# A change to a kernel

A Trainium2 kernel in Tile for eight cores. Each change is traced through the code before it is run; then its result is given, and at the end why.

## The inputs

From the reference program:

~~~python
kernel_name = 'mk_xattn_ffn_d1_seqx_r2_866993'
~~~

The reference program's inputs, by name, type and shape, before any split over the cores:

~~~text
x: bfloat16 [8, 512, 512]
ctx_1024: bfloat16 [8, 77, 512]
L0_xattn_Wq: bfloat16 [512, 512]
L0_xattn_bq: bfloat16 [512]
L0_xattn_Wk: bfloat16 [512, 512]
L0_xattn_bk: bfloat16 [512]
L0_xattn_Wv: bfloat16 [512, 512]
L0_xattn_bv: bfloat16 [512]
L0_ffn_W_qkv: bfloat16 [512, 1536]
L0_ffn_b_qkv: bfloat16 [1536]
L0_ffn_W_gate: bfloat16 [512, 8]
L0_ffn_b_gate: bfloat16 [8]
L0_ffn_W_experts: bfloat16 [8, 512, 512]
L0_ffn_b_experts: bfloat16 [8, 512]
~~~

## The kernel

This version passes the check below. Lines that stand in the diff are not repeated here, as marked.

~~~python
import concourse.bass as bass
from concourse import mybir
from concourse.libnrt import (
    PhysicalAddress,
    get_dma_mask_from_physical,
    logical_to_physical_core_id,
)
from concourse.masks import make_identity
BF = mybir.dt.bfloat16
F32 = mybir.dt.float32
ACT = mybir.ActivationFunctionType
OP = mybir.AluOpType
AX = mybir.AxisListType
ENG = mybir.EngineType
GROUP = [list(range(8))]
CORES = ("core_a", "core_b", "hbm")
D, S, E, H, NE = 512, 512, 77, 16, 8
# ... lines 18 to 23 stand in the diff
    x_d = ins["x"][0]
    ext_d = ins["ctx_1024"][0]
    def wt(ap):
        return ap.rearrange("(t p) f -> p t f", p=128)
    with (
        tc.sbuf_pool(name="const", bufs=1) as cst,
        tc.sbuf_pool(name="wts", bufs=1) as wp,
        tc.sbuf_pool(name="act", bufs=1) as ap_,
        tc.sbuf_pool(name="work", bufs=2) as wk,
        tc.sbuf_pool(name="es", bufs=3) as esp,
    ):
        x = ap_.tile([128, 4, D], BF, name="x")
        xr = wt(x_d)
        for t in range(4):
            (nc.sync if t % 2 == 0 else nc.scalar).dma_start(out=x[:, t, :], in_=xr[:, t, :])
        wq = wp.tile([128, 4, D], BF, name="wq")
        wkk = wp.tile([128, 4, D], BF, name="wkk")
        ext = wp.tile([E, D], BF, name="ext")
        wv = wp.tile([128, 4, D], BF, name="wv")
        wqkv = wp.tile([128, 4, 3 * D], BF, name="wqkv")
        wg = wp.tile([128, 4, NE], BF, name="wg")
        we = wp.tile([128, NE, 4, D], BF, name="we")
        rows = wp.tile([12, 128], BF, name="rows")
        bvb = cst.tile([128, D], BF, name="bvb")
        bv2b = cst.tile([128, D], BF, name="bv2b")
        bgb = cst.tile([128, NE], BF, name="bgb")
        bex = cst.tile([NE, D], BF, name="bex")
        nc.scalar.dma_start(out=wkk[:], in_=wt(ins["L0_xattn_Wk"][:, :]))
        nc.sync.dma_start(out=wq[:], in_=wt(ins["L0_xattn_Wq"][:, :]))
        nc.sync.dma_start(out=ext[:], in_=ext_d)
        nc.sync.dma_start(out=rows[0:4, :], in_=ins["L0_xattn_bq"][:].rearrange("(a b) -> a b", b=128))
        nc.sync.dma_start(out=rows[4:12, :], in_=ins["L0_ffn_b_qkv"][0 : 2 * D].rearrange("(a b) -> a b", b=128))
        nc.sync.dma_start(out=bvb[:], in_=ins["L0_xattn_bv"][:].partition_broadcast(128))
        nc.sync.dma_start(out=wv[:], in_=wt(ins["L0_xattn_Wv"][:, :]))
        nc.sync.dma_start(out=wg[:], in_=wt(ins["L0_ffn_W_gate"][:, :]))
        nc.sync.dma_start(out=bgb[:], in_=ins["L0_ffn_b_gate"][:].partition_broadcast(128))
        wqkv_d = wt(ins["L0_ffn_W_qkv"][:, :])
        for j in (2, 0, 1):
            nc.sync.dma_start(out=wqkv[:, :, j * D : (j + 1) * D], in_=wqkv_d[:, :, j * D : (j + 1) * D])
        nc.sync.dma_start(out=bv2b[:], in_=ins["L0_ffn_b_qkv"][2 * D : 3 * D].partition_broadcast(128))
# ... lines 64 to 270 stand in the diff
                        nc.tensor.matmul(
                            sc[:, j, :], k2T[32 * j : 32 * j + 32, g, kt * 128 : (kt + 1) * 128],
                            q2T[32 * j : 32 * j + 32, g, :], start=True, stop=True,
# ... lines 274 to 326 stand in the diff
~~~

## The check

Each version is built for the chip and then run in the instruction-level simulator with its race detector on. The run must end, and the outputs must be finite and agree with the reference within bounds. A version can fail by a data race, a semaphore race, a deadlock, NaN or inf, wrong values, a read of memory that it has not written, or a refusal by the build. The simulator fills memory that was never written with NaN and refuses most reads of bytes that still belong to an earlier tile. Tile gives a tile its slot at its first write; tiles of one tag take their slots in the order in which the code first writes them, while other ready work may be reordered; a deadlock over slots is found when the kernel is built. The race detector takes semaphore waits and drains, with what follows from them, as order. Queue order serves between TensorE's matmuls and transposes, except in the row-tile case below; on another engine it does not order a compute instruction's write after an earlier compute instruction's read, whatever the distance. It also counts as data races, when nothing orders them, two engines on one PSUM bank and 32-partition quadrant, reads included; two matmuls from different row tiles of one tiling mode into one bank and quadrant; and two Pool instructions in which different Q7 cores both read or both write the same 16 partitions, the cores being counted from each operand's start partition. A wait on an engine's compute instruction covers its earlier compute instructions. Most reads of SBUF or PSUM bytes last written under another tensor's name are refused, padding included.

## Change 1, to the kernel above

~~~diff
--- before.py
+++ after.py
@@ -18,6 +18,34 @@
 EPS = 1e-5
 def input_shard_spec():
     return {"x": (CORES, None, None), "ctx_1024": (CORES, None, None)}
+BOUND = 60.0
+def fallback(tc, nc, psum, wk, att, q2T, k2T, vaug, blk, ident, scale):
+    qm = wk.tile([128, 128], BF, name="fqm", bufs=1)
+    mx = wk.tile([128, 1], F32, name="fmx", bufs=1)
+    pr = wk.tile([128, S], BF, name="fpr", bufs=1)
+    pT = wk.tile([128, 4, 128], BF, name="fpT", bufs=1)
+    ri = wk.tile([128, 1], F32, name="fri", bufs=1)
+    with tc.For_i(0, 4, 1) as qt, tc.For_i(0, 4, 1) as g:
+        for j in range(4):
+            sc = psum.tile([128, S], F32, name="fsc", tag="sc")
+            tp = psum.tile([128, 4, 128], BF, name="ftp", tag="po0")
+            po = psum.tile([128, 33], F32, name="fpo", tag="po1")
+            nc.vector.tensor_scalar(qm[:], q2T[:, bass.ds(g, 1), bass.ds(qt * 128, 128)].squeeze(1), blk[:, j : j + 1], None, OP.mult)
+            nc.tensor.matmul(sc[:], qm[:], k2T[:, bass.ds(g, 1), :].squeeze(1), start=True, stop=True)
+            nc.vector.tensor_reduce(mx[:], sc[:], axis=AX.X, op=OP.max)
+            nc.vector.tensor_scalar(mx[:], mx[:], -scale, None, OP.mult)
+            nc.scalar.activation(pr[:], sc[:], ACT.Exp, bias=mx[:], scale=scale)
+            for kt in range(4):
+                nc.tensor.transpose(tp[:, kt, :], pr[:, kt * 128 : (kt + 1) * 128], ident[:])
+            nc.vector.tensor_copy(pT[:], tp[:])
+            for kt in range(4):
+                nc.tensor.matmul(
+                    po[:], pT[:, kt, :], vaug[:, kt, bass.ds(g * 4 + j, 1), :].squeeze(1), start=(kt == 0), stop=(kt == 3)
+                )
+            nc.vector.reciprocal(ri[:], po[:, 32:33])
+            nc.vector.tensor_scalar(
+                att[:, bass.ds(qt, 1), bass.ds(g * 128 + j * 32, 32)].squeeze(1), po[:, 0:32], ri[:], None, OP.mult
+            )
 def kernel(tc, ins, outs):
     nc = tc.nc
     out = outs[0]
@@ -64,207 +92,375 @@
         nc.sync.dma_start(out=bex[:], in_=ins["L0_ffn_b_experts"][:, :])
         for e in range(NE):
             nc.sync.dma_start(out=we[:, e], in_=wt(ins["L0_ffn_W_experts"][e]))
+        zt = cst.tile([128, S], BF, name="zt")
+        nc.vector.memset(zt[:], 0.0)
+        epst = cst.tile([128, 1], F32, name="epst")
+        nc.vector.memset(epst[:], EPS)
         ident = cst.tile([128, 128], BF, name="ident")
         make_identity(nc, ident[:])
-        epst = cst.tile([128, 1], F32, name="epst")
-        nc.vector.memset(epst[:], EPS)
         iota8 = cst.tile([128, NE], F32, name="iota8")
         nc.gpsimd.iota(iota8[:], pattern=[[1, NE]], base=0, channel_multiplier=0, allow_small_or_imprecise_dtypes=True)
+        blk = cst.tile([128, 4], F32, name="blk")
+        nc.gpsimd.memset(blk[:], 1.0)
+        nc.gpsimd.affine_select(
+            out=blk[:], in_=blk[:], pattern=[[-32, 4]], base=0, channel_multiplier=1, compare_op=OP.is_ge, fill=0.0
+        )
+        nc.gpsimd.affine_select(
+            out=blk[:], in_=blk[:], pattern=[[32, 4]], base=31, channel_multiplier=-1, compare_op=OP.is_ge, fill=0.0
+        )
+        ones = cst.tile([128, 1], F32, name="ones")
+        nc.gpsimd.memset(ones[:], 1.0)
         vaug = ap_.tile([128, 4, H, 33], BF, name="vaug")
         nc.gpsimd.memset(vaug[:], 1.0)
-        def layernorm(src, dst, nm, psp):
-            st = wk.tile([128, 4, 6], F32, name=nm + "st")
-            mv = wk.tile([128, 4, 2], F32, name=nm + "mv")
-            rs = wk.tile([128, 4], F32, name=nm + "rs")
-            dT = ap_.tile([128, 4, S], BF, name=nm + "T")
-            for t in range(4):
-                nc.vector.bn_stats(st[:, t, :], src[:, t, :])
-                nc.vector.bn_aggr(mv[:, t, :], st[:, t, :])
-                nc.scalar.activation(rs[:, t : t + 1], mv[:, t, 1:2], ACT.Ln, bias=epst[:])
-                nc.scalar.activation(rs[:, t : t + 1], rs[:, t : t + 1], ACT.Exp, scale=-0.5)
-                nc.vector.tensor_scalar(
-                    dst[:, t, :], src[:, t, :], mv[:, t, 0:1], rs[:, t : t + 1], OP.subtract, OP.mult
-                )
-                tp = psp.tile([128, 4, 128], BF, name="tp", tag="tp", bufs=2)
-                for c in range(4):
-                    nc.tensor.transpose(tp[:, c, :], dst[:, t, c * 128 : (c + 1) * 128], ident[:])
-                if t % 2 == 0:
-                    nc.scalar.copy(dT[:, :, t * 128 : (t + 1) * 128], tp[:])
-                else:
-                    nc.vector.tensor_copy(dT[:, :, t * 128 : (t + 1) * 128], tp[:])
-            return dT
+        dmy = cst.tile([128, 1], F32, name="dmy")
         xb = ap_.tile([128, 4, D], BF, name="xb", tag="xb")
         x1 = ap_.tile([128, 4, D], BF, name="x1")
-        h = ap_.tile([128, 4, D], BF, name="h")
+        h = ap_.tile([128, 4, D], BF, name="h", tag="h")
+        hT = ap_.tile([128, 4, S], BF, name="hT")
         h2 = ap_.tile([128, 4, D], BF, name="h2")
-        with tc.psum_pool(name="psA", bufs=1) as psA:
-            bT = cst.tile([128, 12], F32, name="bT")
-            tpb = psA.tile([128, 12], BF, name="tpb", tag="tp", bufs=2)
-            nc.tensor.transpose(tpb[:], rows[:], ident[:12, :12])
-            nc.vector.tensor_copy(bT[:], tpb[:])
-            wkT = wp.tile([128, 4, D], BF, name="wkT")
-            extT = wp.tile([128, 4, E], BF, name="extT")
-            for hh in range(4):
-                tp = psA.tile([128, 4, 128], BF, name="tp", tag="tp", bufs=2)
+        h2T = ap_.tile([128, 4, S], BF, name="h2T")
+        x1b = ap_.tile([128, 4, D], BF, name="x1b", tag="xb")
+        att = ap_.tile([128, 4, D], BF, name="att", tag="vtok")
+        q2T = ap_.tile([128, 4, S], BF, name="q2T", tag="qT")
+        k2T = ap_.tile([128, 4, S], BF, name="k2T", tag="h")
+        hs = ap_.tile([128, NE, 4, S], BF, name="hs")
+        cb = ap_.tile([128, NE, S], BF, name="cb")
+        cT = wk.tile([NE, 4, 128], BF, name="cT", bufs=1)
+        flag = wk.tile([1, 1], mybir.dt.int32, name="flag", bufs=1)
+        with tc.manual_schedule(engines={ENG.PE, ENG.Activation, ENG.DVE}):
+            with tc.psum_pool(name="psA", bufs=1) as psA:
+                def tpt():
+                    return psA.tile([128, 4, 128], BF, name="tp", tag="tp", bufs=2)
+                def mmt():
+                    return psA.tile([128, S], F32, name="mm", tag="mm", bufs=4)
+                nc.scalar.activation(dmy[:], epst[:], ACT.Sqrt)
+                wu = mmt()
+                for i in range(9):
+                    nc.tensor.matmul(wu[:], zt[:, :128], zt[:], start=True, stop=True)
+                st = wk.tile([128, 4, 6], F32, name="st", bufs=1)
+                mv = wk.tile([128, 4, 2], F32, name="mv", bufs=1)
+                sd = wk.tile([128, 4], F32, name="sd", bufs=1)
+                rs = wk.tile([128, 4], F32, name="rs", bufs=1)
+                wkT = wp.tile([128, 4, D], BF, name="wkT")
+                extT = wp.tile([128, 4, E], BF, name="extT")
+                bT = cst.tile([128, 12], F32, name="bT")
+                def stats(t):
+                    nc.vector.bn_stats(st[:, t, :], x[:, t, :])
+                    nc.vector.bn_aggr(mv[:, t, :], st[:, t, :])
+                    nc.scalar.activation(sd[:, t : t + 1], mv[:, t, 1:2], ACT.Sqrt, bias=epst[:])
+                def norm(t):
+                    nc.vector.reciprocal(rs[:, t : t + 1], sd[:, t : t + 1])
+                    nc.vector.tensor_scalar(
+                        h[:, t, :], x[:, t, :], mv[:, t, 0:1], rs[:, t : t + 1], OP.subtract, OP.mult
+                    )
+                def transp(src, dstT, t):
+                    tp = tpt()
+                    for c in range(4):
+                        nc.tensor.transpose(tp[:, c, :], src[:, t, c * 128 : (c + 1) * 128], ident[:])
+                    nc.scalar.copy(dstT[:, :, t * 128 : (t + 1) * 128], tp[:])
+                def wk_tr(hh):
+                    tp = tpt()
+                    for a in range(4):
+                        nc.tensor.transpose(tp[:, a, :], wkk[:, a, hh * 128 : (hh + 1) * 128], ident[:])
+                    nc.scalar.copy(wkT[:, hh, :], tp[:].rearrange("p a b -> p (a b)"))
+                stats(0)
+                stats(1)
+                norm(0)
+                transp(h, hT, 0)
+                stats(2)
+                norm(1)
+                transp(h, hT, 1)
+                stats(3)
+                nc.scalar.activation(dmy[:], sd[:, 3:4], ACT.Exp, scale=0.0)
+                norm(2)
+                transp(h, hT, 2)
+                norm(3)
+                transp(h, hT, 3)
+                tpb = psA.tile([128, 12], BF, name="tpb", tag="tp", bufs=2)
+                nc.tensor.transpose(tpb[:], rows[:], ident[:12, :12])
+                nc.vector.tensor_copy(bT[:], tpb[:])
+                wk_tr(0)
+                kx = wk.tile([128, 4, E], BF, name="kx", bufs=1)
+                qT = ap_.tile([128, 4, S], BF, name="qT", tag="qT")
+                for c in range(4):
+                    pq = mmt()
+                    for a in range(4):
+                        nc.tensor.matmul(
+                            pq[:], wq[:, a, c * 128 : (c + 1) * 128], hT[:, a, :], start=(a == 0), stop=(a == 3)
+                        )
+                    nc.vector.tensor_scalar(qT[:, c, :], pq[:], bT[:, c : c + 1], None, OP.add)
+                    if c < 3:
+                        wk_tr(c + 1)
+                    if c == 1:
+                        tp = tpt()
+                        for a in range(4):
+                            nc.tensor.transpose(tp[:, a, :E], ext[:, a * 128 : (a + 1) * 128], ident[:E, :E])
+                        nc.scalar.copy(extT[:], tp[:, :, :E])
+                    if c == 2:
+                        pk = psA.tile([128, 4, E], F32, name="pk", tag="mm", bufs=4)
+                        for hh in range(4):
+                            for a in range(4):
+                                nc.tensor.matmul(
+                                    pk[:, hh, :], wkk[:, a, hh * 128 : (hh + 1) * 128], extT[:, a, :],
+                                    start=(a == 0), stop=(a == 3),
+                                )
+                        nc.scalar.copy(kx[:], pk[:])
+                vext = wk.tile([E, D], BF, name="vext", bufs=1)
+                vtok = ap_.tile([128, 4, D], BF, name="vtok", tag="vtok")
+                pe_ = mmt()
                 for a in range(4):
-                    nc.tensor.transpose(tp[:, a, :], wkk[:, a, hh * 128 : (hh + 1) * 128], ident[:])
-                nc.scalar.copy(wkT[:, hh, :], tp[:].rearrange("p a b -> p (a b)"))
-            tp = psA.tile([128, 4, 128], BF, name="tp", tag="tp", bufs=2)
-            for a in range(4):
-                nc.tensor.transpose(tp[:, a, :E], ext[:, a * 128 : (a + 1) * 128], ident[:E, :E])
-            nc.scalar.copy(extT[:], tp[:, :, :E])
-            hT = layernorm(x, h, "h", psA)
-            for t in range(4):
-                nc.gpsimd.tensor_tensor(xb[:, t, :], x[:, t, :], bvb[:], OP.add)
-            kx = wk.tile([128, 4, E], BF, name="kx", bufs=1)
-            pk = psA.tile([128, 4, E], F32, name="pk", tag="mm", bufs=4)
-            for hh in range(4):
-                for a in range(4):
-                    nc.tensor.matmul(
-                        pk[:, hh, :], wkk[:, a, hh * 128 : (hh + 1) * 128], extT[:, a, :], start=(a == 0), stop=(a == 3)
-                    )
-            nc.vector.tensor_copy(kx[:], pk[:])
-            qT = ap_.tile([128, 4, S], BF, name="qT", tag="qT")
-            for c in range(4):
-                pq = psA.tile([128, S], F32, name="pq", tag="mm", bufs=4)
-                for a in range(4):
-                    nc.tensor.matmul(
-                        pq[:], wq[:, a, c * 128 : (c + 1) * 128], hT[:, a, :], start=(a == 0), stop=(a == 3)
-                    )
-                if c % 2 == 0:
-                    nc.scalar.activation(qT[:, c, :], pq[:], ACT.Identity, bias=bT[:, c : c + 1])
-                else:
-                    nc.vector.tensor_scalar(qT[:, c, :], pq[:], bT[:, c : c + 1], None, OP.add)
-            ps_s = psA.tile([128, 4, E], F32, name="ps_s", tag="ss", bufs=1)
-            sself = wk.tile([128, 4], F32, name="sself", bufs=1)
-            for t in range(4):
-                pp = psA.tile([128, D], F32, name="pp", tag="mm", bufs=4)
-                for hh in range(4):
-                    lw = qT[:, hh, t * 128 : (t + 1) * 128]
-                    nc.tensor.matmul(pp[:], lw, wkT[:, hh, :], start=(hh == 0), stop=(hh == 3))
-                    nc.tensor.matmul(ps_s[:, t, :], lw, kx[:, hh, :], start=(hh == 0), stop=(hh == 3))
-                jk = wk.tile([128, D], BF, name="jk")
-                nc.vector.tensor_tensor_reduce(
-                    out=jk[:], in0=pp[:], in1=h[:, t, :], op0=OP.mult, op1=OP.add, scale=1.0, scalar=0.0,
-                    accum_out=sself[:, t : t + 1],
-                )
-            nm = wk.tile([128, 4], F32, name="nm", bufs=1)
-            nc.vector.tensor_reduce(nm[:], ps_s[:], axis=AX.X, op=OP.max)
-            nc.vector.tensor_tensor(nm[:], nm[:], sself[:], OP.max)
-            e0 = wk.tile([128, 4], F32, name="e0", bufs=1)
-            nc.vector.tensor_tensor(e0[:], sself[:], nm[:], OP.subtract)
-            nc.vector.tensor_scalar(nm[:], nm[:], -1.0, None, OP.mult)
-            nc.scalar.activation(e0[:], e0[:], ACT.Exp)
-            ee = wk.tile([128, 4, E], BF, name="ee", bufs=1)
-            ssum = wk.tile([128, 4], F32, name="ssum", bufs=1)
-            for t in range(4):
-                nc.scalar.activation(
-                    ee[:, t, :], ps_s[:, t, :], ACT.Exp, bias=nm[:, t : t + 1], accum_out=ssum[:, t : t + 1]
-                )
-            rr = wk.tile([128, 4], F32, name="rr", bufs=1)
-            nc.vector.tensor_tensor(ssum[:], ssum[:], e0[:], OP.add)
-            nc.vector.reciprocal(rr[:], ssum[:])
-            eT = wk.tile([E, 4, 128], BF, name="eT", bufs=1)
-            tp = psA.tile([128, 4, 128], BF, name="tp", tag="tp", bufs=2)
-            for t in range(4):
-                nc.tensor.transpose(tp[:E, t, :], ee[:, t, :], ident[:])
-            nc.scalar.copy(eT[:], tp[:E])
-            dg = wk.tile([128, 4, 128], BF, name="dg", bufs=1)
-            for t in range(4):
-                nc.vector.tensor_scalar(dg[:, t, :], ident[:], e0[:, t : t + 1], None, OP.mult)
-            zT = ap_.tile([128, 4, S], BF, name="zT", tag="zT")
-            for c in range(4):
-                pz = psA.tile([128, S], F32, name="pz", tag="mm", bufs=4)
-                nc.tensor.matmul(
-                    pz[:], ext[:, c * 128 : (c + 1) * 128], eT[:].rearrange("e t s -> e (t s)"),
-                    start=True, stop=False, skip_group_check=True,
-                )
-                for t in range(4):
-                    nc.tensor.matmul(
-                        pz[:, t * 128 : (t + 1) * 128], h[:, t, c * 128 : (c + 1) * 128], dg[:, t, :],
-                        start=False, stop=(t == 3), skip_group_check=True,
-                    )
-                if c % 2 == 0:
-                    nc.scalar.copy(zT[:, c, :], pz[:])
-                else:
-                    nc.vector.tensor_copy(zT[:, c, :], pz[:])
-            for t in range(4):
-                px = psA.tile([128, D], F32, name="px", tag="mm", bufs=4)
-                for c in range(4):
-                    nc.tensor.matmul(
-                        px[:], zT[:, c, t * 128 : (t + 1) * 128], wv[:, c, :], start=(c == 0), stop=(c == 3)
-                    )
-                nc.vector.scalar_tensor_tensor(x1[:, t, :], px[:], rr[:, t : t + 1], xb[:, t, :], OP.mult, OP.add)
-            h2T = layernorm(x1, h2, "g", psA)
-            x1b = ap_.tile([128, 4, D], BF, name="x1b", tag="xb")
-            for t in range(4):
-                nc.gpsimd.tensor_tensor(x1b[:, t, :], x1[:, t, :], bv2b[:], OP.add)
-            pg = psA.tile([128, 4, NE], F32, name="pg", tag="ss", bufs=1)
-            for t in range(4):
-                pv = psA.tile([128, D], F32, name="pv", tag="mm", bufs=4)
-                for a in range(4):
-                    lw = h2T[:, a, t * 128 : (t + 1) * 128]
-                    nc.tensor.matmul(pv[:], lw, wqkv[:, a, 2 * D :], start=(a == 0), stop=(a == 3))
-                    nc.tensor.matmul(pg[:, t, :], lw, wg[:, a, :], start=(a == 0), stop=(a == 3))
-                nc.scalar.copy(vaug[:, t, :, 0:32], pv[:].rearrange("p (h d) -> p h d", d=32))
-            lg = wk.tile([128, 4, NE], F32, name="lg", bufs=1)
-            nc.vector.tensor_tensor(lg[:], pg[:], bgb[:].unsqueeze(1).to_broadcast([128, 4, NE]), OP.add)
+                    nc.tensor.matmul(pe_[:E, :], extT[:, a, :], wv[:, a, :], start=(a == 0), stop=(a == 3))
+                nc.scalar.copy(vext[:], pe_[:E, :])
+                ps_s = psA.tile([128, 4, E], F32, name="ps_s", tag="ss", bufs=1)
+                sself = wk.tile([128, 4], F32, name="sself", bufs=1)
+                mx = wk.tile([128, 4], F32, name="mx", bufs=1)
+                for t in range(4):
+                    pp = mmt()
+                    for hh in range(4):
+                        lw = qT[:, hh, t * 128 : (t + 1) * 128]
+                        nc.tensor.matmul(ps_s[:, t, :], lw, kx[:, hh, :], start=(hh == 0), stop=(hh == 3))
+                        nc.tensor.matmul(pp[:], lw, wkT[:, hh, :], start=(hh == 0), stop=(hh == 3))
+                    jk = wk.tile([128, D], BF, name="jk")
+                    nc.vector.tensor_reduce(mx[:, t : t + 1], ps_s[:, t, :], axis=AX.X, op=OP.max)
+                    nc.vector.tensor_tensor_reduce(
+                        out=jk[:], in0=pp[:], in1=h[:, t, :], op0=OP.mult, op1=OP.add, scale=1.0, scalar=0.0,
+                        accum_out=sself[:, t : t + 1],
+                    )
+                def v_tok(t):
+                    pv = mmt()
+                    for a in range(4):
+                        nc.tensor.matmul(
+                            pv[:], hT[:, a, t * 128 : (t + 1) * 128], wv[:, a, :], start=(a == 0), stop=(a == 3)
+                        )
+                    return pv
+                nm = wk.tile([128, 4], F32, name="nm", bufs=1)
+                e0 = wk.tile([128, 4], F32, name="e0", bufs=1)
+                ee = wk.tile([128, 4, E], BF, name="ee", bufs=1)
+                ssum = wk.tile([128, 4], F32, name="ssum", bufs=1)
+                rr = wk.tile([128, 4], F32, name="rr", bufs=1)
+                dg = wk.tile([128, 4, 128], BF, name="dg", bufs=1)
+                eT = wk.tile([E, 4, 128], BF, name="eT", bufs=1)
+                nc.vector.tensor_tensor(mx[:], mx[:], sself[:], OP.max)
+                nc.vector.tensor_scalar(nm[:], mx[:], -1.0, None, OP.mult)
+                nc.vector.tensor_tensor(e0[:], sself[:], mx[:], OP.subtract)
+                pv = v_tok(0)
+                nc.scalar.copy(vtok[:, 0, :], pv[:])
+                pv1 = v_tok(1)
+                for t in range(4):
+                    nc.scalar.activation(
+                        ee[:, t, :], ps_s[:, t, :], ACT.Exp, bias=nm[:, t : t + 1], accum_out=ssum[:, t : t + 1]
+                    )
+                nc.scalar.activation(e0[:], e0[:], ACT.Exp)
+                nc.scalar.activation(dmy[:], e0[:, 3:4], ACT.Sqrt)
+                nc.scalar.copy(vtok[:, 1, :], pv1[:])
+                pv2 = v_tok(2)
+                tp = tpt()
+                for t in range(4):
+                    nc.tensor.transpose(tp[:E, t, :], ee[:, t, :], ident[:])
+                for t in range(4):
+                    nc.vector.tensor_scalar(dg[:, t, :], ident[:], e0[:, t : t + 1], None, OP.mult)
+                nc.vector.tensor_copy(eT[:], tp[:E])
+                nc.scalar.copy(vtok[:, 2, :], pv2[:])
+                pv3 = v_tok(3)
+                nc.scalar.copy(vtok[:, 3, :], pv3[:])
+                nc.vector.tensor_tensor(ssum[:], ssum[:], e0[:], OP.add)
+                nc.vector.reciprocal(rr[:], ssum[:])
+                xs = wk.tile([128, 4], F32, name="xs", bufs=1)
+                sq = wk.tile([128, 4], F32, name="sq", bufs=1)
+                pg = psA.tile([128, 4, NE], F32, name="pg", tag="ss", bufs=1)
+                for t in range(4):
+                    nc.gpsimd.tensor_tensor(xb[:, t, :], x[:, t, :], bvb[:], OP.add)
+                def x1_mm(t):
+                    px = mmt()
+                    nc.tensor.matmul(px[:], dg[:, t, :], vtok[:, t, :], start=True, stop=False)
+                    nc.tensor.matmul(px[:], eT[:, t, :], vext[:], start=False, stop=True)
+                    return px
+                def x1_stat(t, px):
+                    nc.vector.scalar_tensor_tensor(
+                        x1[:, t, :], px[:], rr[:, t : t + 1], xb[:, t, :], OP.mult, OP.add,
+                        accum_out=xs[:, t : t + 1],
+                    )
+                    nc.vector.tensor_scalar(xs[:, t : t + 1], xs[:, t : t + 1], -1.0 / D, None, OP.mult)
+                    jk = wk.tile([128, D], BF, name="jk")
+                    nc.scalar.activation(
+                        jk[:], x1[:, t, :], ACT.Square, bias=xs[:, t : t + 1], accum_out=sq[:, t : t + 1]
+                    )
+                    nc.scalar.activation(sq[:, t : t + 1], sq[:, t : t + 1], ACT.Sqrt, bias=epst[:], scale=1.0 / D)
+                def x1_norm(t):
+                    nc.vector.reciprocal(rs[:, t : t + 1], sq[:, t : t + 1])
+                    nc.vector.tensor_scalar(
+                        h2[:, t, :], x1[:, t, :], xs[:, t : t + 1], rs[:, t : t + 1], OP.add, OP.mult
+                    )
+                def v_mm(t):
+                    pv = mmt()
+                    for a in range(4):
+                        lw = h2T[:, a, t * 128 : (t + 1) * 128]
+                        nc.tensor.matmul(pg[:, t, :], lw, wg[:, a, :], start=(a == 0), stop=(a == 3))
+                        nc.tensor.matmul(pv[:], lw, wqkv[:, a, 2 * D :], start=(a == 0), stop=(a == 3))
+                    return pv
+                def v_ev(t, pv, eng):
+                    src = pv[:].rearrange("p (h d) -> p h d", d=32)
+                    if eng is nc.scalar:
+                        eng.copy(vaug[:, t, :, 0:32], src)
+                    else:
+                        eng.tensor_copy(vaug[:, t, :, 0:32], src)
+                px = [x1_mm(t) for t in range(3)]
+                x1_stat(0, px[0])
+                px.append(x1_mm(3))
+                x1_stat(1, px[1])
+                x1_norm(0)
+                transp(h2, h2T, 0)
+                x1_stat(2, px[2])
+                x1_norm(1)
+                transp(h2, h2T, 1)
+                pv0 = v_mm(0)
+                x1_stat(3, px[3])
+                nc.scalar.activation(dmy[:], sq[:, 3:4], ACT.Exp, scale=0.0)
+                x1_norm(2)
+                transp(h2, h2T, 2)
+                pv1 = v_mm(1)
+                x1_norm(3)
+                transp(h2, h2T, 3)
+                v_ev(0, pv0, nc.vector)
+                pv2 = v_mm(2)
+                v_ev(1, pv1, nc.scalar)
+                for t in range(4):
+                    nc.gpsimd.tensor_tensor(x1b[:, t, :], x1[:, t, :], bv2b[:], OP.add)
+                def qk_mm(pool, c, j):
+                    pq = pool.tile([128, S], F32, name="pq2", tag="mm" if pool is psA else "pm", bufs=4 if pool is psA else 2)
+                    return pq, [
+                        (
+                            lambda a=a: nc.tensor.matmul(
+                                pq[:], wqkv[:, a, j * D + c * 128 : j * D + (c + 1) * 128], h2T[:, a, :],
+                                start=(a == 0), stop=(a == 3),
+                            )
+                        )
+                        for a in range(4)
+                    ]
+                mq = wk.tile([128, 2, 4], F32, name="mq", bufs=1)
+                def qk_ev(pq, c, j):
+                    dst = (q2T, k2T)[j]
+                    nc.vector.tensor_scalar(dst[:, c, :], pq[:], bT[:, 4 + 4 * j + c : 5 + 4 * j + c], None, OP.add)
+                def qk_abs(c, j):
+                    nc.vector.tensor_reduce(
+                        mq[:, j, c : c + 1], (q2T, k2T)[j][:, c, :], axis=AX.X, op=OP.max, apply_absolute_value=True
+                    )
+                for j in (1, 0):
+                    pq, fs = qk_mm(psA, 0, j)
+                    for f in fs:
+                        f()
+                    qk_ev(pq, 0, j)
+                pv3 = v_mm(3)
+                v_ev(2, pv2, nc.scalar)
+                v_ev(3, pv3, nc.vector)
+                lg = wk.tile([128, 4, NE], F32, name="lg", bufs=1)
+                nc.vector.tensor_tensor(lg[:], pg[:], bgb[:].unsqueeze(1).to_broadcast([128, 4, NE]), OP.add)
             m8 = wk.tile([128, 4, NE], F32, name="m8", bufs=1)
             i8 = wk.tile([128, 4, NE], mybir.dt.uint32, name="i8", bufs=1)
+            i8f = wk.tile([128, 4, 2], F32, name="i8f", bufs=1)
+            ge = wk.tile([128, 4, NE], F32, name="ge", bufs=1)
+            gs = wk.tile([128, 4], F32, name="gs", bufs=1)
+            k0 = wk.tile([128, 4, NE], F32, name="k0", bufs=1)
+            k1 = wk.tile([128, 4, NE], F32, name="k1", bufs=1)
+            comb = wk.tile([128, 4, NE], BF, name="comb", bufs=1)
             for t in range(4):
                 nc.vector.max(m8[:, t, :], lg[:, t, :])
+            nc.vector.tensor_tensor(ge[:], lg[:], m8[:, :, 0:1].to_broadcast([128, 4, NE]), OP.subtract)
+            for t in range(4):
                 nc.vector.max_index(i8[:, t, :], m8[:, t, :], lg[:, t, :])
-            i8f = wk.tile([128, 4, 2], F32, name="i8f", bufs=1)
             nc.vector.tensor_copy(i8f[:], i8[:, :, 0:2])
-            ge = wk.tile([128, 4, NE], F32, name="ge", bufs=1)
-            gs = wk.tile([128, 4], F32, name="gs", bufs=1)
-            nc.vector.tensor_tensor(ge[:], lg[:], m8[:, :, 0:1].to_broadcast([128, 4, NE]), OP.subtract)
-            nc.scalar.activation(ge[:], ge[:], ACT.Exp)
-            nc.vector.tensor_reduce(gs[:], ge[:], axis=AX.X, op=OP.add)
-            nc.vector.reciprocal(gs[:], gs[:])
-            k0 = wk.tile([128, 4, NE], F32, name="k0", bufs=1)
-            k1 = wk.tile([128, 4, NE], F32, name="k1", bufs=1)
             iob = iota8[:].unsqueeze(1).to_broadcast([128, 4, NE])
             nc.vector.tensor_tensor(k0[:], iob, i8f[:, :, 0:1].to_broadcast([128, 4, NE]), OP.is_equal)
             nc.vector.tensor_tensor(k1[:], iob, i8f[:, :, 1:2].to_broadcast([128, 4, NE]), OP.is_equal)
             nc.vector.tensor_tensor(k0[:], k0[:], k1[:], OP.add)
-            nc.vector.tensor_tensor(k0[:], k0[:], ge[:], OP.mult)
-            comb = wk.tile([128, 4, NE], BF, name="comb", bufs=1)
-            nc.vector.tensor_tensor(comb[:], k0[:], gs[:].unsqueeze(2).to_broadcast([128, 4, NE]), OP.mult)
-            cT = wk.tile([NE, 4, 128], BF, name="cT", bufs=1)
-            tp = psA.tile([128, 4, 128], BF, name="tp", tag="tp", bufs=2)
-            for t in range(4):
-                nc.tensor.transpose(tp[:NE, t, :], comb[:, t, :], ident[:])
-            nc.vector.tensor_copy(cT[:], tp[:NE])
-            cdram = nc.dram_tensor("cdram", [NE, S], BF)
-            nc.sync.dma_start(out=cdram[:, :], in_=cT[:].rearrange("e t s -> e (t s)"))
-            cb = ap_.tile([128, NE, S], BF, name="cb")
-            nc.sync.dma_start(
-                out=cb[:], in_=cdram[:, :].rearrange("e s -> (e s)").partition_broadcast(128).rearrange("p (e s) -> p e s", e=NE)
-            )
-            q2T = ap_.tile([128, 4, S], BF, name="q2T", tag="qT")
-            k2T = ap_.tile([128, 4, S], BF, name="k2T", tag="zT")
-            for c in range(4):
-                for j, dst in ((1, k2T), (0, q2T)):
-                    pq = psA.tile([128, S], F32, name="pq2", tag="mm", bufs=4)
-                    for a in range(4):
+            def gate_exp():
+                nc.scalar.activation(ge[:], ge[:], ACT.Exp)
+            def gate_rest(pool):
+                nc.vector.tensor_reduce(gs[:], ge[:], axis=AX.X, op=OP.add)
+                nc.vector.reciprocal(gs[:], gs[:])
+                nc.vector.tensor_tensor(k0[:], k0[:], ge[:], OP.mult)
+                nc.vector.tensor_tensor(comb[:], k0[:], gs[:].unsqueeze(2).to_broadcast([128, 4, NE]), OP.mult)
+                tp = pool.tile([128, 4, 128], BF, name="ctp", tag="pm", bufs=2)
+                for t in range(4):
+                    nc.tensor.transpose(tp[:NE, t, :], comb[:, t, :], ident[:])
+                nc.vector.tensor_copy(cT[:], tp[:NE])
+                cdram = nc.dram_tensor("cdram", [NE, S], BF)
+                nc.sync.dma_start(out=cdram[:, :], in_=cT[:].rearrange("e t s -> e (t s)"))
+                nc.sync.dma_start(
+                    out=cb[:],
+                    in_=cdram[:, :].rearrange("e s -> (e s)").partition_broadcast(128).rearrange("p (e s) -> p e s", e=NE),
+                )
+            def hs_ev(e):
+                nc.vector.tensor_tensor(hs[:, e], h2T[:], cb[:, e, :].unsqueeze(1).to_broadcast([128, 4, S]), OP.mult)
+            recv = [ap_.tile([128, 8, D], BF, name=f"recv{t}") for t in range(4)]
+            stage = [ap_.tile([128, D], BF, name=f"stage{t}") for t in range(4)]
+            scale = 1.0 / (32.0**0.5)
+            with tc.psum_pool(name="psB", bufs=1, reuse_waits="tile") as psB:
+                state = {"pm": {}}
+                def moe_pm(t):
+                    if t not in state["pm"]:
+                        state["pm"][t] = psB.tile([128, D], F32, name="pm", tag="pm", bufs=2)
+                    return state["pm"][t]
+                def moe_ops(t, lo=0, hi=D):
+                    def bias():
+                        nc.tensor.matmul(moe_pm(t)[:, lo:hi], cT[:, t, :], bex[:, lo:hi], start=True, stop=False)
+                    def mm(e, a):
                         nc.tensor.matmul(
-                            pq[:], wqkv[:, a, j * D + c * 128 : j * D + (c + 1) * 128], h2T[:, a, :],
-                            start=(a == 0), stop=(a == 3),
-                        )
-                    nc.vector.tensor_scalar(dst[:, c, :], pq[:], bT[:, 4 + 4 * j + c : 5 + 4 * j + c], None, OP.add)
-        hs = ap_.tile([128, NE, 4, S], BF, name="hs")
-        for e in range(NE):
-            nc.vector.tensor_tensor(
-                hs[:, e], h2T[:], cb[:, e, :].unsqueeze(1).to_broadcast([128, 4, S]), OP.mult
-            )
-        att = ap_.tile([128, 4, D], BF, name="att")
-        recv = [ap_.tile([128, 8, D], BF, name=f"recv{t}") for t in range(4)]
-        stage = [ap_.tile([128, D], BF, name=f"stage{t}") for t in range(4)]
-        with tc.psum_pool(name="psB", bufs=1, reuse_waits="tile") as psB:
-            for g in range(4):
-                po = [psB.tile([128, 2, 4, 33], F32, name=f"po{i}", tag=f"po{i}") for i in range(2)]
-                for kt in range(4):
+                            moe_pm(t)[:, lo:hi], hs[:, e, a, t * 128 : (t + 1) * 128], we[:, e, a, lo:hi],
+                            start=False, stop=(e == NE - 1 and a == 3),
+                        )
+                    return [bias] + [(lambda e=e, a=a: mm(e, a)) for e in range(NE) for a in range(4)]
+                fill = []
+                for c in range(1, 4):
+                    for j in (1, 0):
+                        def start(c=c, j=j):
+                            state["pq"], state["fs"] = qk_mm(psB, c, j)
+                            state["fs"][0]()
+                        def last(c=c, j=j):
+                            state["fs"][3]()
+                            qk_ev(state["pq"], c, j)
+                        fill += [start, lambda: state["fs"][1](), lambda: state["fs"][2](), last]
+                fill += moe_ops(0) + moe_ops(1)
+                done = [0]
+                def filler(n):
+                    for f in fill[done[0] : done[0] + n]:
+                        f()
+                    done[0] = min(len(fill), done[0] + n)
+                def guard():
+                    mp = wk.tile([128, 4], F32, name="mp", bufs=1)
+                    mp4 = wk.tile([128, 4, 4], F32, name="mp4", bufs=1)
+                    nc.vector.tensor_tensor(mp[:], mq[:, 0, :], mq[:, 1, :], OP.mult)
+                    nc.vector.tensor_tensor(
+                        mp4[:], mp[:].unsqueeze(2).to_broadcast([128, 4, 4]),
+                        blk[:].unsqueeze(1).to_broadcast([128, 4, 4]), OP.mult,
+                    )
+                    pb = psB.tile([1, 16], F32, name="pb", tag="sc")
+                    nc.tensor.matmul(pb[:], ones[:], mp4[:].rearrange("p a b -> p (a b)"), start=True, stop=True)
+                    fl = wk.tile([1, 1], F32, name="fl", bufs=1)
+                    nc.vector.tensor_reduce(fl[:], pb[:], axis=AX.X, op=OP.max)
+                    nc.vector.tensor_scalar(flag[:], fl[:], BOUND / scale, None, OP.is_le)
+                po = None
+                units = [(g, kt) for g in range(4) for kt in range(4)]
+                pend = None
+                HS = {4: (0,), 5: (1,), 6: (2, 3), 7: (4, 5), 8: (6,), 9: (7,)}
+                FILL = [4] * 4 + [5] * 12
+                def av(g, kt, es, po, j0, j1):
+                    for j in range(j0, j1):
+                        for qt in range(4):
+                            nc.tensor.matmul(
+                                po[qt // 2][:, qt % 2, j, :], es[:, j, qt * 128 : (qt + 1) * 128],
+                                vaug[:, kt, 4 * g + j, :],
+                                start=(kt == 0 and j == 0 and qt % 2 == 0), stop=(kt == 3), skip_group_check=True,
+                            )
+                def po_ev(g, po):
+                    for i in range(2):
+                        ri = wk.tile([128, 2, 4], F32, name="ri")
+                        nc.vector.reciprocal(ri[:], po[i][:, :, :, 32])
+                        nc.vector.tensor_tensor(
+                            att[:, 2 * i : 2 * i + 2, g * 128 : (g + 1) * 128].rearrange("p u (j d) -> p u j d", d=32),
+                            po[i][:, :, :, 0:32], ri[:].unsqueeze(3).to_broadcast([128, 2, 4, 32]), OP.mult,
+                        )
+                for r, (g, kt) in enumerate(units):
                     sc = psB.tile([128, 4, S], F32, name="sc", tag="sc")
                     es = esp.tile([128, 4, S], BF, name="es")
                     for j in range(4):
@@ -274,53 +470,71 @@
                         )
                     for u in range(2):
                         nc.scalar.activation(
-                            es[:, 2 * u : 2 * u + 2, :], sc[:, 2 * u : 2 * u + 2, :], ACT.Exp, scale=1.0 / (32.0**0.5)
-                        )
-                    for j in range(4):
-                        for qt in range(4):
-                            nc.tensor.matmul(
-                                po[qt // 2][:, qt % 2, j, :], es[:, j, qt * 128 : (qt + 1) * 128], vaug[:, kt, 4 * g + j, :],
-                                start=(kt == 0 and j == 0 and qt % 2 == 0), stop=(kt == 3), skip_group_check=True,
-                            )
-                for i in range(2):
-                    ri = wk.tile([128, 2, 4], F32, name="ri")
-                    nc.vector.reciprocal(ri[:], po[i][:, :, :, 32])
-                    for u in range(2):
-                        nc.vector.tensor_tensor(
-                            att[:, 2 * i + u, g * 128 : (g + 1) * 128].rearrange("p (j d) -> p j d", d=32),
-                            po[i][:, u, :, 0:32], ri[:, u, :].unsqueeze(2).to_broadcast([128, 4, 32]), OP.mult,
-                        )
-            with tc.collective(replica_groups=GROUP, shared_outs=[r[:] for r in recv], sems=4) as cc:
-                for t in range(4):
-                    y1 = wk.tile([128, D], BF, name="y1")
-                    nc.gpsimd.tensor_tensor(y1[:], att[:, t, :], x1b[:, t, :], OP.add)
-                    pm = psB.tile([128, D], F32, name="pm", tag="pm", bufs=2)
-                    nc.tensor.matmul(pm[:], cT[:, t, :], bex[:], start=True, stop=False)
-                    for e in range(NE):
-                        for a in range(4):
-                            nc.tensor.matmul(
-                                pm[:], hs[:, e, a, t * 128 : (t + 1) * 128], we[:, e, a, :],
-                                start=False, stop=(e == NE - 1 and a == 3),
-                            )
-                    nc.vector.tensor_tensor(stage[t][:], pm[:], y1[:], OP.add)
-                    rows_t = out[:, t * 128 : (t + 1) * 128, :].rearrange("r p d -> p r d")
-                    for arm in tc.SwitchCoreId([ENG.Pool, ENG.SP], n=256):
-                        me = arm.logical % 8
-                        dst = logical_to_physical_core_id(arm.logical - me, arm.node_id_4, trn_type="TRN2")
-                        if me:
-                            pa = PhysicalAddress.from_phys(dst, node_id=arm.node_id_4)
-                            cc.remote_dma(
-                                recv[t][:, me, :], stage[t][:], remote_sem=cc.sems[t], pid=pa.pnc, routing_id=pa.rid,
-                                dma_engine_mask=get_dma_mask_from_physical(arm.pa.phys, dst),
-                            )
+                            es[:, 2 * u : 2 * u + 2, :], sc[:, 2 * u : 2 * u + 2, :], ACT.Exp, scale=scale
+                        )
+                    if r == 0:
+                        gate_exp()
+                    if pend:
+                        av(*pend, 2, 4)
+                        if pend[1] == 3:
+                            po_ev(pend[0], pend[3])
+                    if kt == 0:
+                        po = [psB.tile([128, 2, 4, 33], F32, name=f"po{i}", tag=f"po{i}") for i in range(2)]
+                    for e in HS.get(r, ()):
+                        hs_ev(e)
+                    filler(FILL[r])
+                    if r == 0:
+                        gate_rest(psB)
+                    if 6 <= r < 14:
+                        qk_abs((r - 6) // 2, r % 2)
+                    av(g, kt, es, po, 0, 2)
+                    pend = (g, kt, es, po)
+                av(*pend, 2, 4)
+                po_ev(pend[0], pend[3])
+                guard()
+                with tc.collective(replica_groups=GROUP, shared_outs=[r[:] for r in recv], sems=5) as cc:
+                    def send(i, t, lo, hi):
+                        nc.vector.tensor_tensor(stage[t][:, lo:hi], moe_pm(t)[:, lo:hi], x1b[:, t, lo:hi], OP.add)
+                        rows_t = out[:, t * 128 : (t + 1) * 128, lo:hi].rearrange("r p d -> p r d")
+                        for arm in tc.SwitchCoreId([ENG.Pool, ENG.SP], n=256):
+                            me = arm.logical % 8
+                            dst = logical_to_physical_core_id(arm.logical - me, arm.node_id_4, trn_type="TRN2")
+                            if me:
+                                pa = PhysicalAddress.from_phys(dst, node_id=arm.node_id_4)
+                                cc.remote_dma(
+                                    recv[t][:, me, lo:hi], stage[t][:, lo:hi], remote_sem=cc.sems[i], pid=pa.pnc,
+                                    routing_id=pa.rid, dma_engine_mask=get_dma_mask_from_physical(arm.pa.phys, dst),
+                                )
+                            else:
+                                cc.wait_entry_barrier(synchronizes=[recv[t][:, :, lo:hi]])
+                                n = sum(
+                                    get_dma_mask_from_physical(
+                                        logical_to_physical_core_id(arm.logical + r, arm.node_id_4, trn_type="TRN2"), dst
+                                    ).bit_count()
+                                    for r in range(1, 8)
+                                )
+                                nc.sync.dma_start(out=rows_t[:, 0, :], in_=stage[t][:, lo:hi])
+                                cc.wait_inc(cc.sems[i], n, acquire=[recv[t][:, :, lo:hi]])
+                                nc.sync.dma_start(out=rows_t[:, 1:, :], in_=recv[t][:, 1:, lo:hi])
+                    safe = nc.values_load(
+                        flag[:], min_val=0, max_val=1,
+                        skip_runtime_bounds_check_because="the flag is the result of a comparison",
+                    )
+                    with tc.If(safe < 1):
+                        fallback(tc, nc, psB, wk, att, q2T, k2T, vaug, blk, ident, scale)
+                    for t in range(4):
+                        nc.gpsimd.tensor_tensor(x1b[:, t, :], att[:, t, :], x1b[:, t, :], OP.add)
+                    filler(len(fill))
+                    for t in range(4):
+                        if t < 2:
+                            send(t, t, 0, D)
+                        elif t == 2:
+                            for f in moe_ops(2):
+                                f()
+                            send(2, 2, 0, D)
                         else:
-                            cc.wait_entry_barrier(synchronizes=[recv[t][:]])
-                            n = sum(
-                                get_dma_mask_from_physical(
-                                    logical_to_physical_core_id(arm.logical + r, arm.node_id_4, trn_type="TRN2"), dst
-                                ).bit_count()
-                                for r in range(1, 8)
-                            )
-                            nc.sync.dma_start(out=rows_t[:, 0, :], in_=stage[t][:])
-                            cc.wait_inc(cc.sems[t], n, acquire=[recv[t][:]])
-                            nc.sync.dma_start(out=rows_t[:, 1:, :], in_=recv[t][:, 1:, :])
+                            for k, (lo, hi) in enumerate(((0, D // 2), (D // 2, D))):
+                                state["pm"].pop(3, None)
+                                for f in moe_ops(3, lo, hi):
+                                    f()
+                                send(3 + k, 3, lo, hi)
~~~

### Trace

1. The diff, in order.
 - `BOUND` and `fallback` are new. Tiles: `fqm`, `fmx`, `fpr`, `fpT`, `fri` in `wk`; `fsc`, `ftp`, `fpo` under the PSUM tags `sc`, `po0`, `po1`.
 - Constants `zt`, `blk`, `ones`, `dmy` are new.
 - Tags are shared anew: `h` with `k2T`, `vtok` with `att`, `qT` with `q2T`, `xb` with `x1b`.
 - The front half runs under `manual_schedule` for PE, Activation and DVE; `psA` has `tp` 2, `mm` 4, `ss` 1.
 - The context product becomes `dg`·`vtok` plus `eT`·`vext`, and layernorm uses Sqrt.
 - Gating is split into `gate_exp` and `gate_rest`; q/k projections and experts become `fill` entries in the 16-unit loop.
 - `guard` writes `flag`; `tc.If` chooses the fallback.
 - The sends use five semaphores, the last row block in two halves.

2. Is every new constant written first? `zt`, `epst`, `blk`, `ones` and `vaug` have memsets before use. For `blk`, the first select keeps p-32j >= 0 and the second 31-p+32j >= 0, so column j is one on partitions 32j to 32j+31. Both selects keep each partition in place, so each Q7 core reads only what it wrote. `dmy` is only written.

3. Do the shared tags hold two live tiles? `k2T` is first written by `qk_ev(pq, 0, 1)`; the last reader of `h` is the `tensor_tensor_reduce` for t=3, far earlier. `att` is first written at r=4 by `po_ev`; `vtok` is last read in `x1_mm(3)`. `q2T` follows the last `lw = qT[...]`. `x1b` follows `x1_stat(3)`, the last reader of `xb`. The early `tile()` calls take no slot, so the written order decides, and it agrees.

4. Can the fixed engine order deadlock over `mm`? Trace the tight stretch: px0, px1, px2, px3, pv0, pv1, pv2, pq(k), pq(q), pv3. pv0 needs px0 free, by `x1_stat(0, ...)`, earlier. pv1 needs px1, pv2 needs px2; both stats precede. pq(k) needs px3, read in `x1_stat(3, px[3])`. pq(q) needs pv0, evacuated by `v_ev(0, pv0, nc.vector)` before pv2. pv3 needs pv1, evacuated by `v_ev(1, pv1, nc.scalar)`. Earlier, pe_, pp0 to pp3 and the four `v_tok` tiles each have their reader before the fourth successor. Every `tp` is read right after its fill. `pg` takes the `ss` slot after the four Exp reads of `ps_s`. All waits point backward in code.

5. PSUM space: `psA` is 2+4+1 = 7 banks. `psB` is `sc` 4 ([128,4,512] fp32 is 8 KiB), `po0`, `po1`, `pm` 2, which is 8. It fits exactly, and `pb`, `fsc`, `ftp`, `fpo` are no larger than their tags.

6. Is a bank shared by engines? DVE reads `ps_s[:, t, :]` while PE goes on to t+1 in the same tile; Tile orders same-bank pairs of one tensor. The score matmuls in four row tiles each hit their own bank, as `sc[:, j, :]` is 2 KiB.

7. SBUF sum, as it is large, in bytes per partition.
 - const 4608; wts 63424; es 12288.
 - act: ten 4096 slots (x, xb, x1, h, hT, h2, h2T, vtok, qT, and `stage` in total), vaug 4224, hs 32768, cb 8192, recv 32768, giving 118912.
 - wk: about 9024 plus 2368 for the fallback, giving 11392.

 Total 210624, under about 208 KiB. The same count for the version before is 3488+63424+123008+12288+10208 = 212416, which was accepted, so this one is smaller.

8. Do fillers run before their inputs? `fill` has 24 q/k entries and 66 expert entries, 90 in all. Cumulative after each r: 4, 8, 12, 16, 21, 26, 31, 36, 41, 46, ... 76. Group c=1 is done after r=1, needed at r=4; c=2 after r=3, needed at r=8; c=3 after r=5, needed at r=12. Expert entry (e,a) of t=0 sits at 25+4e+a. Entry 25 runs at r=5; `hs_ev(0)` ran at r=4. e=1 begins at 29 in r=6, written in r=5; e=4 begins at 41 in r=9, written at r=7; e=7 begins at 53 in r=11, written at r=9. `cT` is written at r=0 in `gate_rest`, before entry 24. `qk_abs` covers c=0..3, j=0,1 for r=6..13, after all q/k evictions.

9. `pm` slots: pq2 (c=1,k), `ctp`, five more pq2, then pm0 from entry 24 and pm1 from entry 57. Each pq2 is evicted in its own `last`. pm2 needs pm0, read in `send(0, ...)`, earlier; pm3's halves need pm1 and pm2, both sent earlier. `state["pm"].pop(3, None)` makes the second half a new tile. No cycle.

10. Accumulation in `po`: the start at kt=0, j=0, qt 0 and 2 clears each bank once; (qt 1, j 0) and later columns find clear bits and overwrite. `av(...,0,2)` then, one unit later, `av(*pend, 2, 4)` keeps this order. New `po` tiles are first written after `po_ev` of the previous g. `es` has three slots and at most two live.

11. Values. `dg` transposed times `vtok` gives e0·v per token; `eT`·`vext` adds the context part; `rr` and `xb` finish as before. `xs` becomes minus the mean, `sq` is sqrt(mean square + eps), and `x1_norm` adds `xs` and multiplies by its reciprocal. The second Sqrt reads the sum with scale 1/D. The guard bounds |q·k| by a sum of maxima, so where `flag` is 1 exp stays below e^60, finite in bf16.

12. Operand rules: `po_ev` now has three free dimensions on `po` (132, 33, 1), with one PSUM input. `px`, `pp`, `pg` and `moe_pm` are each the only PSUM input. Pool reads only SBUF. The transposes of 77 columns zero column 77, which `tp[:, :, :E]` does not read.

13. The fallback: `qm` masks one head, so the 128-row product is that head's score; the maximum, Exp, transposes and normalization are right. `flag` is written in `guard` before `values_load`. pm0 and pm1 stay live across the If, in banks that it does not touch. How the builder treats loops inside an If inside a collective is not shown by the printed lines; the Trainium skill does not say.

14. Sends: indices 0, 1, 2, 3, 4 match `sems=5`. Halves of `stage[3]` and `recv[3]` are disjoint columns, so the second DVE write does not meet the first remote read. The `x1b` additions by Pool precede the DVE reads through tracked dependencies.

15. No fault was followed to its end. The riskiest new access is the reuse of the `h` slot by `k2T`, closed by the `tensor_tensor_reduce` reads of `h` standing before `qk_ev(pq, 0, j)`. What remains open is the If with nested loops within the collective. The forecast is a pass.

Verdict before the run: it passes the check (chance of passing: 72 in 100).

### Result

The version passed the check.

## Why change 1 passed

A near version read memory that it had not written, or went out of bounds:

~~~text
concourse.bass_interp.WorkerFailure: Worker process crashed during simulation: 1 (exit code 1), 2 (exit code 1), 3 (exit code 1), 4 (exit code 1), 5 (exit code 1), 6 (exit code 1), 7 (exit code 1), 8 (exit code 1)
Worker 1 raised RuntimeError: Attempt to read data for sbuf tensor hs_178 (id: 37) accessed memory that's uninitialized
(The other workers' errors are in this exception's `raised`, and on stderr.)
~~~

From that version to this one:

~~~diff
--- before.py
+++ after.py
@@ -443,4 +443,5 @@
                 units = [(g, kt) for g in range(4) for kt in range(4)]
                 pend = None
+                HS = {4: (0,), 5: (1,), 6: (2, 3), 7: (4, 5), 8: (6,), 9: (7,)}
                 FILL = [4] * 4 + [5] * 12
                 def av(g, kt, es, po, j0, j1):
@@ -480,10 +481,11 @@
                     if kt == 0:
                         po = [psB.tile([128, 2, 4, 33], F32, name=f"po{i}", tag=f"po{i}") for i in range(2)]
+                    for e in HS.get(r, ()):
+                        hs_ev(e)
                     filler(FILL[r])
                     if r == 0:
                         gate_rest(psB)
-                    if 4 <= r < 12:
-                        hs_ev(r - 4)
-                        qk_abs((r - 4) // 2, r % 2)
+                    if 6 <= r < 14:
+                        qk_abs((r - 6) // 2, r % 2)
                     av(g, kt, es, po, 0, 2)
                     pend = (g, kt, es, po)
~~~

The weakest place is the meeting of `filler(FILL[r])` with `hs_ev`. After 24 projection entries and one bias entry, `mm(e, a)` is entry 25+4e+a. `FILL = [4] * 4 + [5] * 12` makes r=9 run entries 41 to 45, r=10 run 46 to 50 and r=11 run 51 to 55. Experts 5, 6 and 7 begin at 45, 49 and 53, so they are first read at r=9, 10 and 11.

`HS = {4: (0,), 5: (1,), 6: (2, 3), 7: (4, 5), 8: (6,), 9: (7,)}`, looped over before `filler(FILL[r])`, writes these experts at r=7, 8 and 9. Experts 0 to 4 begin at 25, 29, 33, 37 and 41, in r=5 to 9, and are written at r=4, 5, 6, 6 and 7.

The near version ran `hs_ev(r - 4)` after the filler. Expert 5 was then written at r=9, behind entry 45 of the same unit; experts 6 and 7 were late likewise. Its message names `hs_178` as uninitialized; the read is likely entry 45, as the message does not name the matmul. The rule comes from the message and the check's text: most reads of bytes not yet written are refused. A read issued in code before its write has no earlier write to depend on.

On a chip. No chip run of this version is shown, and a pass in the simulator leaves that open.

The trace in hindsight. Step 8 decided it: it numbered the fill entries and set the first reads of four experts against their `hs_ev` trips. Recounted, its figures hold: 90 entries, "Entry 25 runs at r=5", 53 in r=11. It gave experts 0, 1, 4 and 7 but not 5 and 6, which the near version also broke; these come out right here (45 at r=9 after r=7, 49 at r=10 after r=8). Step 1 is false in one place and too narrow in another, neither of which bears on the result. It lists `qT` with `q2T` and `xb` with `x1b` among the tags shared anew, but the removed lines already give those pairs the tags `qT` and `xb`; only `h` with `k2T` and `vtok` with `att` are new. It puts only the front half under `manual_schedule`, but by the indentation the `psB` part stands inside it too. The space total 210624, the slot chains of steps 4 and 9 and the eight banks also recount. Step 15 named the `h` slot as riskiest, while the near run shows `hs`. Step 13's doubt about loops inside the If is settled as far as the build accepting it; whether the fallback arm ran is not shown.

To carry over. When matmuls are dealt out as filler across loop trips, number the entries and compare each operand's first reading trip with its writing trip, for every index. Within one trip, check whether the write stands before the filler call.
